# A change to a kernel

A Trainium2 kernel in raw Bass. Each change is traced through the code before it is run; then its result is given, and at the end why.

## The inputs

From the reference program:

~~~python
kernel_name = 'mk_gnn_resnorm_d4_gnn_r16_01fff4'
~~~

The reference program's inputs, by name, type and shape:

~~~text
x: float32 [6250, 128]
src: int32 [100000]
dst: int32 [100000]
edge_attr_3: float32 [100000, 3]
edge_weight: float32 [100000]
L0_gnn_W_att_w: float32 [128, 128]
L0_gnn_W_att_b: float32 [128]
L0_gnn_W1_w: float32 [128, 128]
L0_gnn_W1_b: float32 [128]
L0_gnn_W2_w: float32 [128, 128]
L0_gnn_W2_b: float32 [128]
L0_gnn_a: float32 [256, 1]
L1_gnn_Wq: float32 [128, 128]
L1_gnn_Wk: float32 [128, 128]
L1_gnn_Wv: float32 [128, 128]
L1_gnn_We: float32 [3, 4]
L1_gnn_Wo: float32 [128, 128]
L1_gnn_bo: float32 [128]
L1_gnn_Wm: float32 [256, 128]
L1_gnn_bm: float32 [128]
L2_gnn_We1: float32 [256, 64]
L2_gnn_be1: float32 [64]
L2_gnn_We2: float32 [64, 64]
L2_gnn_be2: float32 [64]
L2_gnn_Wn1: float32 [192, 128]
L2_gnn_bn1: float32 [128]
L2_gnn_Wn2: float32 [128, 128]
L2_gnn_bn2: float32 [128]
L3_gnn_W1: float32 [128, 128]
L3_gnn_b1: float32 [128]
L3_gnn_W2: float32 [128, 128]
L3_gnn_b2: float32 [128]
~~~

## The kernel

This version passes the check below. Parts that the changes do not touch are left out, as marked.

~~~python
import concourse.bass as bass
from concourse import mybir
from contextlib import ExitStack
F32 = mybir.dt.float32
BF16 = mybir.dt.bfloat16
I32 = mybir.dt.int32
U32 = mybir.dt.uint32
ALU = mybir.AluOpType
ACT = mybir.ActivationFunctionType
AX = mybir.AxisListType
P = 128
D = 128
N, E = 6250, 100000
ET = -(-E // P)
BT = 4
NT = -(-N // (P * BT)) * BT
NB = NT // BT
NP = NT * P
G = 4
RING = 4
USED = -(-N // P)
STEPS = -(-(ET + USED - 1) // (G * RING)) * G * RING
GROUPS = STEPS // G
ITERS = GROUPS // RING
SB = -(-STEPS // P)
COLS = SB * P
# ... lines 27 to 33 left out
AW = 132
H, HD = 4, 32
# ... lines 36 to 45 left out
class Chain:
    def __init__(self, eng, sem, base=0):
        self.eng, self.sem, self.base, self.n = eng, sem, base, 0
    def __call__(self, instruction):
        self.n += 1
        return instruction.then_inc(self.sem, 1)
    def wait(self):
        self.eng.wait_ge(self.sem, self.base + self.n)
# ... lines 54 to 63 left out
def build(nc, x, edge_i, edge_f, W_att_w, W_att_b, W1_w, W1_b, W2_w, W2_b, a_vec,
# ... lines 65 to 67 left out
    with ctx:
# ... lines 69 to 71 left out
        def sem(name, early_only=True):
            if early_only and early_sems is not None:
                early_sems.append(early.enter_context(nc.semaphore(name)))
                return early_sems[-1]
            return ctx.enter_context(nc.semaphore(name))
        def dram(name, shape):
            return nc.dram_tensor(name, shape, F32, kind="Internal").ap()
        t0 = dram("table_attention", [NP, 2 * D])
# ... lines 80 to 89 left out
        xs = sb("x_nodes", [P, NT, D])
# ... lines 91 to 93 left out
        arena = sb("arena", [P, NT * 3 * D // 2 + RING * G * 2 * D])
# ... lines 95 to 102 left out
        src_t = sb("src_t", [P, COLS], I32)
        dst_score = look[:, :, :].rearrange("p t c -> p (t c)")
# ... lines 105 to 126 left out
        ident = sb("ident", [P, P])
# ... lines 128 to 137 left out
        w_in = sb("w_in", [P, 3, D])
        a2 = sb("a2", [P, 2])
        ab = sb("ab", [P, 1])
        w0 = sb("w0", [P, AW])
        wad = sb("wad", [P, 4])
        b0 = sb("b0", [P, AW])
        w2T = sb("w2T", [P, D])
# ... lines 145 to 147 left out
        web = sb("web", [P, 3 * H])
# ... lines 149 to 158 left out
        wn2 = sb("wn2", [P, D])
        bn2b = sb("bn2b", [P, D])
        wg1 = sb("wg1", [P, D])
        wg2 = sb("wg2", [P, D])
        bg1c = sb("bg1c", [P, 1])
# ... lines 164 to 170 stand in the diff
        stat = sb("stat", [P, BT, 8])
        mv = sb("mv", [P, BT, 2])
        rs = sb("rs", [P, NT, 2 * H])
        top = sb("top", [1, 4])
        kv_row = ew[0:1, 0:ET]
        last_i = key[0:1, 0:ET].bitcast(I32)
# ... lines 177 to 183 stand in the diff
        keys = accf[:, 0:ET]
        one_row = accf[:, ET:2 * ET]
        src_f = accf[:, 2 * ET:2 * ET + COLS]
        attr = [hot[:, :, :, :].rearrange("p a b c -> p (a b c)").bitcast(F32)[:, 0:COLS],
                hotT[:, :, :].rearrange("p a b -> p (a b)").bitcast(F32)[:, 0:COLS],
                wide[:, :, :, :].rearrange("p a b c -> p (a b c)")[:, 0:COLS]]
        ok_row = wide[:, :, :, :].rearrange("p a b c -> p (a b c)")[:, COLS:2 * COLS]
# ... lines 191 to 203 left out
        bank = [pair[n // 2][:, (n % 2) * 512:(n % 2 + 1) * 512] for n in range(8)]
        tile_rows = ringf[:, 0:2 * COLS].bitcast(I32).rearrange("p (b e r) -> p b e r", b=SB, e=2)
# ... lines 206 to 221 left out
        rounds = sem("gather_rounds", False)
        gathered = [sem(f"gathered{g}", False) for g in range(RING)]
        conv_gathered = [sem(f"conv_gathered{g}", False) for g in range(CRING)]
        conv_count = [0] * CRING
        slots_out = sem("slots_out", False)
        gcount = [0]
        v, s_, t_, q_ = nc.vector, nc.scalar, nc.tensor, nc.gpsimd
        loaded_dst, loaded_w, loaded_x = sem("loaded_dst"), sem("loaded_w"), sem("loaded_x")
        iota_made, const_made = sem("iota_made"), sem("const_made")
        prep_v = sem("prep_vector")
        node_out, steps_got, keys_done, tiles_done = sem("node_out"), sem("steps_got"), sem("keys_done"), sem("tiles_done")
        rows_ready, rows_T, rows_kept = sem("rows_ready"), sem("rows_T"), sem("rows_kept")
        w_T, scratch_used, node_in = sem("w_T"), sem("scratch_used"), sem("node_in")
        tile_row_done, keys_T = sem("tile_row_done"), sem("keys_T")
# ... lines 236 to 241 stand in the diff
            def _(sp):
                with nc.allow_non_contiguous_dma(reason="last dst of each tile, columns of biases"):
                    sp.dma_start(last_i[:, :], edge_i[:, 2 * P - 1:2 * P].rearrange("t one -> one t")).then_inc(loaded_dst, 16)
                    def w(dst, src):
                        NW[0] += 16
# ... lines 247 to 258 stand in the diff
                    w(wq[:, :], Wq)
                    row(web[:, :], We.rearrange("c h -> (c h)"))
                    w(wo[:, :], Wo)
                    w(boc[:, :], bo.rearrange("(o one) -> o one", one=1))
                    w(wm[:, :, :], Wm.rearrange("(c p) o -> p c o", p=P))
                    row(bmb[:, :], bm)
# ... lines 265 to 271 left out
                    w(bn1c[:, :], bn1.rearrange("(o one) -> o one", one=1))
                    w(wn2[:, :], Wn2)
                    row(bn2b[:, :], bn2)
                    w(wg1[:, :], G1)
# ... lines 276 to 286 stand in the diff
                    sp.wait_ge(node_out, 16)
# ... lines 288 to 293 stand in the diff
                sp.wait_ge(slots_out, 16)
                sp.wait_ge(t0_filled, 16)
            @block.gpsimd
            def _(pool):
                q_.iota(iota_i[:, :], pattern=[[1, P]], base=0, channel_multiplier=0).then_inc(iota_made, 1)
                q_.iota(part_i[:, :], pattern=[[P, SB]], base=0, channel_multiplier=1).then_inc(iota_made, 1)
                q_.iota(src_i[0:1, 0:ET], pattern=[[1, ET]], base=0, channel_multiplier=0).then_inc(iota_made, 1)
                q_.memset(ident[:, :], 0.0).then_inc(iota_made, 1)
                q_.memset(pick_last[:, :], 0.0).then_inc(iota_made, 1)
# ... lines 303 to 308 left out
                for b in range(SB):
                    at = bass.IndirectOffsetOnAxis(ap=put_i[:, :, :].rearrange("p a b -> p (a b)")[:, b:b + 1].bitcast(U32), axis=0)
                    q_.indirect_dma_start(got_i[:, b, :], None, edge_i, at).then_inc(steps_got, 16)
                    q_.indirect_dma_start(got_f[:, b, :], None, edge_f, at).then_inc(steps_got, 16)
# ... lines 313 to 315 left out
            def _(dve):
                ch = Chain(dve, prep_v)
                v.memset(tile_rows[:, :, 0, :], 0)
                v.memset(tile_rows[:, :, 1, :], PAD_DST).then_inc(rows_cleared, 1)
# ... lines 320 to 334 left out
                v.tensor_add(kv_row[:, :], kv_row[:, :], junk[0:1, :, :].rearrange("p a b -> p (a b)")[:, 0:ET]).then_inc(tile_row_done, 1)
# ... lines 336 to 352 left out
                for m in (8 * CSLOTS, 4 * CSLOTS, 2 * CSLOTS, CSLOTS):
                    ch.wait()
                    ch(v.tensor_scalar(out=small[:, 3, SB:2 * SB], in0=slot, scalar1=float(m), scalar2=float(-m), op0=ALU.is_ge, op1=ALU.mult))
                    ch.wait()
# ... lines 357 to 362 stand in the diff
                ch(v.tensor_scalar(out=small[:, 0, 0:SB], in0=small[:, 2, 0:SB], scalar1=float(NT - 1), scalar2=None, op0=ALU.min))
                ch.wait()
                v.tensor_copy(part_i[:, :], small[:, 0, 0:SB]).then_inc(tiles_done, 1)
# ... lines 366 to 372 stand in the diff
                ch(v.tensor_scalar(out=pad_key, in0=tile_rows[:, :, 1, :], scalar1=float(1 << KEY_BITS), scalar2=KEY_PAD, op0=ALU.is_ge, op1=ALU.mult))
                ch(v.tensor_copy(sign_i[:, :], part[:, 0:1]))
                ch(v.memset(key[:, COLS:SORT], KEY_PAD))
                ch(v.tensor_scalar(out=part1[:, :], in0=part[:, :], scalar1=1.0, scalar2=None, op0=ALU.add))
                ch.wait()
                ch(v.tensor_tensor(out=keys_i, in0=keys_i, in1=tile_rows[:, :, 1, :], op=ALU.bitwise_or))
# ... lines 379 to 388 left out
                dve.wait_ge(steps_got, 32 * SB)
                ch(v.tensor_copy(got_if, got_i))
                ch.wait()
                for b in range(SB):
# ... lines 393 to 400 stand in the diff
                    ch(v.tensor_copy(rel[:, at], c0[:, P:2 * P]))
                    ch(v.tensor_copy(ew[:, at], c0[:, 2 * P:3 * P]))
                    ch(v.tensor_copy(attr[0][:, at], c0[:, 3 * P:4 * P]))
                    ch(v.tensor_copy(attr[1][:, at], c1[:, 0:P]))
                    v.tensor_copy(attr[2][:, at], c1[:, P:2 * P]).then_inc(rows_kept, 1)
                dve.wait_ge(rows_kept, SB)
# ... lines 407 to 409 left out
                ch(v.tensor_scalar(out=ok_row, in0=rel[:, :], scalar1=0.0, scalar2=None, op0=ALU.is_ge))
                ch.wait()
                ch(v.scalar_tensor_tensor(out=ok_row, in0=rel[:, :], scalar=float(P), in1=ok_row, op0=ALU.is_lt, op1=ALU.mult))
                ch.wait()
# ... lines 414 to 430 stand in the diff
                pe.wait_ge(tile_row_done, 1)
# ... lines 432 to 438 stand in the diff
                t_.matmul(bank[5][:, 2:4], ab[:, 0:1].to_broadcast([P, P]), a2[:, :], start=True, stop=True).then_inc(w_T, 1)
                pe.wait_ge(tiles_ready, 1)
# ... lines 441 to 457 stand in the diff
            return a.rearrange("p a b -> p (a b)")
        def arrived(eng, i, g):
            eng.wait_ge(gathered[g], 16 * G * (gcount[0] + i + 1))
        def place(k, g, placed, *columns):
            for now, every in columns + ((idx_now, src_i),):
                last = s_.copy(now[:, g * G:(g + 1) * G], every[:, bass.ds(k * G, G)])
            last.then_inc(placed, 1)
        def gather(pool, i, g, past, table, width, placed):
# ... lines 466 to 470 left out
            pool.sem_inc(rounds, 1)
# ... lines 472 to 492 left out
        def norm_stats(ch, y, var):
            ch.eng.sem_inc(rounds, 1)
# ... lines 495 to 497 left out
            ch.eng.sem_inc(rounds, 1)
# ... lines 499 to 507 left out
        def normalize(act, b, y, outs, factors_made):
            act.wait_ge(factors_made, b + 1)
            for u in range(BT):
                last = s_.activation(outs[u], y[:, u, :], ACT.Identity, scale=stat[:, u, 6:7], bias=stat[:, u, 7:8])
            return last
# ... lines 513 to 583 stand in the diff
        (sort_rows, sort_T, sort_kept, sort_written, sort_last, sort_lastB, sort_steps, sort_rel, sort_relT, sort_slots, sort_nodes,
         sort_out) = (sem(f"sort_{n}") for n in (
             "rows", "T", "kept", "written", "last", "last_spread", "steps", "rel", "rel_T", "slots", "nodes", "out"))
        sort_got = sem("sort_got", False)
        sort_rows_out = sem("sort_rows_out")
        rel_out = junk[:, 1, :].bitcast(BF16)[:, 0:COLS]
# ... lines 590 to 593 left out
        with nc.Block() as block:
            @block.vector
            def _(dve):
                regs = node_regs(dve, "l0_node", RING)
                now_at = [0]
                def sorting():
# ... lines 600 to 619 left out
                    def turn():
                        ch.wait()
                        turned.append((now_at[0], now, then))
                        dve.sem_inc(sort_rows, 1)
# ... lines 624 to 701 left out
                    v.tensor_tensor(out=then.rearrange("q (b p) -> q b p", **by_block), in0=last_i.rearrange("q (b p) -> q b p", **by_block),
                                    in1=iota[:, 1:1 + SORT // P].unsqueeze(2).to_broadcast([P, SORT // P, P]), op=ALU.add).then_inc(sort_last, 1)
# ... lines 704 to 757 left out
                def step(i, g, past, left):
                    k = i * RING + g
                    ch = Chain(dve, l0_v, 2 * k)
                    add = back(*later(i, g, -2)) if past >= 2 else lambda u: None
# ... lines 762 to 781 left out
                def back(i, g):
                    k = i * RING + g
                    nodes = nodes_of(dve, regs, g)
                    def add(u):
# ... lines 786 to 791 left out
                        v.tensor_add(here, here, bank[2 * (g % 2) + u // 2][:, (u % 2) * AW:(u % 2) * AW + D + 2]).then_inc(l0_acc[u], 1)
# ... lines 793 to 801 left out
                dve.sem_inc(l0_acc[G - 1], 2)
                load_nodes(dve, regs, 0, 0)
                unrolled(step_and_load)
                for g in range(RING - 2, RING):
                    add = back(ITERS - 1, g)
                    for u in range(G):
                        add(u)
                late["gathered"] = True
                next(sort, None)
            @block.gpsimd
            def _(pool):
                pool.wait_ge(t0_out, 16 * NB)
                edge_rounds(pool, lambda i, g, past, left: gather(pool, i, g, past, t0, D + 2, l0_placed))
                pool.wait_ge(sort_steps, 1)
                pool.wait_ge(sort_written, 16)
                for b in range(SB):
                    at = bass.IndirectOffsetOnAxis(ap=put_i[:, :, :].rearrange("p a b -> p (a b)")[:, b:b + 1].bitcast(U32), axis=0)
                    q_.indirect_dma_start(key[:, b * P:(b + 1) * P], None, sorted_dram, at).then_inc(sort_got, 16)
            @block.sync
            def _(sp):
                sp.wait_ge(sort_rows, len(turned))
                sp.dma_start(sorted_dram.rearrange("(p t) e -> p (t e)", p=P), turned[-1][1]).then_inc(sort_written, 16)
                with nc.allow_non_contiguous_dma(reason="step tables"):
                    sp.wait_ge(sort_nodes, 1)
                    sp.dma_start(step2_node_dram.rearrange("(b p) -> p b", p=P), part_i[:, :]).then_inc(sort_out, 16)
                    sp.wait_ge(sort_slots, 1)
                    sp.dma_start(step2_slot_dram.rearrange("(b p) -> p b", p=P), slot_i[:, :]).then_inc(sort_out, 16)
                sp.wait_ge(sort_rows_out, 1)
                sp.dma_start(rel2_dram.rearrange("(b p e) -> p b e", p=P, b=SB), rel_out.rearrange("p (b e) -> p b e", b=SB)).then_inc(sort_out, 16)
                sp.wait_ge(sort_out, 48)
            @block.scalar
            def _(act):
                turns = {at: (n, columns) for n, (at, _, columns) in enumerate(turned)}
                def keep_turned(n, columns):
                    for h in range(2):
                        act.wait_ge(sort_T, 2 * n + h + 1)
                        s_.copy(columns[:, h * 512:(h + 1) * 512], bank[4 + h]).then_inc(sort_kept, 1)
# ... lines 839 to 857 left out
            def _(pe):
                turns = {at: (n, rows) for n, (at, rows, _) in enumerate(turned)}
                def turn(n, rows):
                    pe.wait_ge(sort_rows, n + 1)
                    for b in range(SORT // P):
                        last = t_.transpose(pair[2][:, b * P:(b + 1) * P], rows[:, b * P:(b + 1) * P], ident[:, :])
                        if b % 4 == 3:
                            last.then_inc(sort_T, 1)
# ... lines 866 to 889 left out
        (n1_hn, n1_c, n1_mixed, n1_prod, n1_prodT, n1_prodT_kept, n1_mm, n1_xn, n1_xnT, n1_xnT_kept, n1_kv_mm, n1_q_mm, n1_kv_kept, n1_q0,
         n1_cx, t1_out, t1_free, n1_copied, n1_v, n1_deg, n1_dis, n1_var, n1_std) = (sem(f"n1_{n}") for n in (
             "hn", "c", "mixed", "prod", "prodT", "prodT_kept", "mm", "xn", "xnT", "xnT_kept", "kv_mm", "q_mm", "kv_kept", "q0",
             "c_x", "t1_out", "t1_free", "copied", "vector", "deg", "dis", "var", "std"))
        n1_factors = sem("n1_factors")
        N1 = 2 + NORM
        with nc.Block() as block:
            @block.vector
            def _(dve):
# ... lines 899 to 907 left out
                def batch(b, past, left):
# ... lines 909 to 912 left out
                    v.tensor_tensor(out=flat(tY), in0=bank[1][:, :], in1=flat(tC), op=ALU.add).then_inc(n1_mixed, 1)
# ... lines 914 to 942 left out
            def _(pe):
                def turn(b):
                    pe.wait_ge(n1_prod, b + 1)
                    for u in range(BT):
                        last = t_.transpose(bank[0][:, u * P:(u + 1) * P], tB[:, u, :], ident[:, :])
                    last.then_inc(n1_prodT, 1)
# ... lines 949 to 953 left out
                def project(b):
# ... lines 955 to 983 left out
            def _(act):
                def front(b):
                    act.wait_ge(n1_prodT, b + 1)
                    s_.copy(rT[:, 0, :], bank[0][:, :]).then_inc(n1_prodT_kept, 1)
# ... lines 988 to 991 left out
                def keys_values(b):
# ... lines 993 to 995 left out
                    s_.copy(flat(tKV[:, 2:4, :]), bank[4][:, :]).then_inc(n1_kv_kept, 1)
                def batch(b, past, left):
# ... lines 998 to 1003 left out
                    normalize(act, b, xs[:, tiles(b), :], [tN[:, u, :] for u in range(BT)], n1_factors).then_inc(n1_xn, 1)
# ... lines 1005 to 1009 left out
                    s_.copy(rT[:, 1, :], bank[2][:, :]).then_inc(n1_xnT_kept, 1)
                act.sem_inc(n1_kv_kept, 1)
# ... lines 1012 to 1019 left out
            def _(pool):
                def front(b, before=True):
# ... lines 1022 to 1024 left out
                    pool.sem_inc(rounds, 1)
                    q_.tensor_tensor(out=tC, in0=tA, in1=xs[:, tiles(b), :], op=ALU.add).then_inc(n1_cx, 1)
                    pool.wait_ge(n1_cx, b + 1)
                    q_.tensor_tensor(out=tC, in0=tC, in1=b2[:, :].unsqueeze(1).to_broadcast([P, BT, D]), op=ALU.add).then_inc(n1_c, 1)
                def batch(b, past, left):
# ... lines 1030 to 1032 left out
                    pool.sem_inc(rounds, 1)
                    q_.tensor_copy(xs[:, tiles(b), :], tN).then_inc(n1_copied, 1)
                pool.sem_inc(n1_copied, 1)
# ... lines 1036 to 1039 left out
            def _(sp):
                sp.sem_inc(t1_free, 1)
                with sp.Fori(0, NB) as b:
                    sp.wait_ge(n1_kv_kept, b + 2)
                    sp.dma_start(t1.rearrange("(t p) c -> p t c", p=P)[:, tiles(b), :], tKV).then_inc(t1_out, 16)
                    sp.wait_ge(t1_out, 16 * b + 16)
                    sp.sem_inc(t1_free, 1)
        (l1_placed, l1_away, l1_hot, l1_hotT, l1_hot_kept, l1_q, l1_gm, l1_gmT, l1_top, l1_topB, l1_neg, l1_p, l1_wide, l1_sum,
         l1_v) = (sem(f"l1_{n}") for n in (
             "placed", "away", "hot", "hotT", "hot_kept", "query", "group_max", "group_max_T", "top", "top_spread", "neg_top", "prob",
             "wide", "sum", "vector"))
        l1_acc = [sem(f"l1_acc{u}") for u in range(G)]
        TR, QB, MB, SUM = bank[0], (bank[1], bank[2]), bank[3], 4
        with nc.Block() as block:
            @block.gpsimd
            def _(pool):
                pool.wait_ge(t1_out, 16 * NB)
                edge_rounds(pool, lambda i, g, past, left: gather(pool, i, g, past, t1, 2 * D, l1_placed))
            @block.scalar
            def _(act):
# ... lines 1060 to 1064 left out
                def far_away(i, g, past):
# ... lines 1066 to 1069 left out
                    for u in range(G):
                        last = s_.activation(away[:, u * P:(u + 1) * P], iota[:, :], ACT.Abs, scale=-1.0,
                                             bias=rel_now[:, g * G + u:g * G + u + 1])
                    last.then_inc(l1_away, 1)
                def one_hot(i, g, past):
# ... lines 1075 to 1078 left out
                    s_.activation(flat(hotf[:, g, :, :]), away, ACT.Relu, scale=-1.0, bias=1.0).then_inc(l1_hot, 1)
# ... lines 1080 to 1082 left out
                def weights(i, g):
                    act.wait_ge(l1_neg, i * RING + g + 1)
                    s_.activation(wide[:, g, :, D:AW], lg[:, g, 1, :].rearrange("p (u h) -> p u h", u=G), ACT.Exp,
                                  bias=small[:, g, 1:2])
                    s_.activation(small[:, g, 2:3], small[:, (g - 1) % RING, 1:2], ACT.Exp, scale=-1.0,
                                  bias=small[:, g, 1:2]).then_inc(l1_p, 1)
# ... lines 1089 to 1109 left out
            def _(pe):
                regs = node_regs(pe, "l1_q")
                def turn(i, g):
                    pe.wait_ge(l1_hot, i * RING + g + 1)
                    for u in range(G):
                        last = t_.transpose(TR[:, u * P:(u + 1) * P], hotf[:, g, u, :], ident[:, :])
                    last.then_inc(l1_hotT, 1)
# ... lines 1117 to 1151 left out
            def _(dve):
                regs = node_regs(dve, "l1_node")
                L1 = 5
                def add(i, g, u, nodes):
# ... lines 1156 to 1224 left out
            def _(sp):
                for used in early_sems[0::4]:
                    sp.sem_clear(used)
            @block.scalar
            def _(act):
                for used in early_sems[1::4]:
                    act.sem_clear(used)
            @block.vector
            def _(dve):
                for used in early_sems[2::4]:
                    dve.sem_clear(used)
            @block.tensor
            def _(pe):
                for used in early_sems[3::4]:
                    pe.sem_clear(used)
# ... lines 1240 to 1250 left out
        with nc.Block() as block:
# ... lines 1252 to 1331 left out
            def _(pe):
                def turn(b):
                    pe.wait_ge(n2_staged, b + 1)
                    for u in range(BT):
                        last = t_.transpose(bank[2][:, u * P:(u + 1) * P], tX[:, u, :], ident[:, :])
                    last.then_inc(n2_xT, 1)
                    pe.wait_ge(n2_agg, b + 1)
                    for u in range(BT):
                        last = t_.transpose(bank[0][:, u * P:(u + 1) * P], tB[:, u, :], ident[:, :])
                    last.then_inc(n2_aggT, 1)
                def project(b):
                    pe.wait_ge(n2_aggT_kept, b + 1)
                    t_.matmul(bank[1][:, :], wo[:, :], rT[:, 0, :], start=True, stop=True).then_inc(n2_o_mm, 1)
# ... lines 1345 to 1438 left out
            def _(sp):
                sp.dma_start(step2_node, step2_node_dram[0:STEPS].rearrange("(one s) -> one s", one=1)).then_inc(n2_rows, 16)
                sp.dma_start(step2_slot, step2_slot_dram[0:STEPS].rearrange("(one s) -> one s", one=1)).then_inc(n2_rows, 16)
                sp.sem_inc(t2_free, 1)
                with sp.Fori(0, NB) as b:
                    sp.wait_ge(n2_e_kept, b + 1)
                    sp.dma_start(t2.rearrange("(t p) c -> p t c", p=P)[:, tiles(b), :], tT2).then_inc(t2_out, 16)
                    sp.wait_ge(t2_out, 16 * b + 16)
                    sp.sem_inc(t2_free, 1)
                sp.wait_ge(n2_rows, 32)
# ... lines 1449 to 1467 left out
        with nc.Block() as block:
# ... lines 1469 to 1471 left out
            def _(pool):
                def step(i, g, k):
                    pool.wait_ge(l2_placed, from_group(k, LAG))
                    landed(pool, i, g, k)
                    pool.sem_inc(rounds, 1)
                    for u in range(CG):
                        slot = g * CG + u
                        q_.indirect_dma_start(mlp_ring[:, slot * EH:(slot + 1) * EH], None, t2, bass.IndirectOffsetOnAxis(
                            ap=idx_now[:, slot:slot + 1].bitcast(U32), axis=0)).then_inc(conv_gathered[g], 16)
                pool.wait_ge(t2_out, 16 * NB)
                conv_rounds(pool, step, CTILE_GROUPS)
            @block.sync
            def _(sp):
                def rows(k, n):
                    sp.dma_start(rel_rows[:, n, :], rel2_dram[bass.ds(k * CG * P, 2 * CG * P)].partition_broadcast(P)).then_inc(l2_rel_in[n], 16)
                for n in range(2):
                    rows(2 * n, n)
                with sp.Fori(1, CSTEP_GROUPS // 4) as i:
                    for n in range(2):
                        sp.wait_ge(l2_hotT, i * 4 + 2 * n - 2)
                        rows(i * 4 + 2 * n, n)
# ... lines 1493 to 1526 left out
            def _(pe):
# ... lines 1528 to 1538 left out
                def turn(k, g):
                    pe.wait_ge(l2_s1, k + 1)
                    at_least(pe, l2_s1T_kept, k, 0)
                    pe.sem_inc(rounds, 1)
                    for u in range(CG // 2):
                        at = slice(u * P, (u + 1) * P)
                        last = t_.transpose(ST[:, at], junk[:, g % 2, at], ident[:, :])
                    last.then_inc(l2_s1T, 1)
# ... lines 1547 to 1580 left out
            def _(dve):
                first = [dve.alloc_register(f"l2_node{g}") for g in range(2)]
# ... lines 1583 to 1604 left out
                def add(k, g):
# ... lines 1606 to 1636 left out
            def _(sp):
                with sp.Fori(0, NB) as b:
                    sp.wait_ge(n3_t_kept, b + 1)
                    sp.dma_start(t3.rearrange("(t p) c -> p t c", p=P)[:, tiles(b), :], tab[:, tiles(b), 0:D]).then_inc(t3_out, 16)
                sp.wait_ge(slots_out, 16)
                sp.dma_start(step_slot, step_slot_dram[0:STEPS].rearrange("(one s) -> one s", one=1)).then_inc(n3_slots, 16)
                sp.wait_ge(t3_out, 16 * NB)
                sp.wait_ge(n3_slots, 16)
# ... lines 1645 to 1773 left out
        def convolution(name, table, table_out):
            placed, hot_made, summed, added = (sem(f"{name}_{n}") for n in ("placed", "hot", "sum", "acc"))
            with nc.Block() as block:
# ... lines 1777 to 1831 left out
                def _(dve):
                    first = [dve.alloc_register(f"{name}_node{g}") for g in range(2)]
# ... lines 1834 to 1878 left out
            def _(pe):
                with pe.Fori(0, NB) as b:
                    pe.wait_ge(n4_r, b + 1)
                    for u in range(BT):
                        last = t_.transpose(bank[0][:, u * P:(u + 1) * P], tB[:, u, :], ident[:, :])
                    last.then_inc(n4_rT, 1)
                    pe.wait_ge(n4_rT_kept, b + 1)
                    pe.wait_ge(n4_kept, b + 1)
                    for u in range(BT):
                        last = t_.matmul(bank[1][:, u * P:(u + 1) * P], rT[:, 0, u * P:(u + 1) * P], wg2[:, :], start=True, stop=True)
                    last.then_inc(n4_mm, 1)
            @block.scalar
            def _(act):
                with act.Fori(0, NB) as b:
                    act.wait_ge(n4_rT, b + 1)
                    s_.activation(rT[:, 0, :], bank[0][:, :], ACT.Relu, bias=bg1c[:, 0:1]).then_inc(n4_rT_kept, 1)
            @block.gpsimd
            def _(pool):
                pool.wait_ge(n4_own, NB)
                q_.memset(acc_all[:, :, :], 0.0)
            @block.sync
            def _(sp):
                sp.sem_inc(n4_kept, 1)
                with sp.Fori(0, NB) as b:
                    sp.wait_ge(n4_kept, b + 2)
                    sp.dma_start(t4.rearrange("(t p) c -> p t c", p=P)[:, tiles(b), :], tab[:, tiles(b), 0:D]).then_inc(t4_out, 16)
                sp.wait_ge(t4_out, 16 * NB)
# ... lines 1906 to 1931 left out
            def _(act):
                def batch(b, past, left):
                    if past:
                        act.wait_ge(n5_done, b)
                    root(act, b, n5_var, n5_std)
                    normalize(act, b, xs[:, tiles(b), :], [flat(tab[:, bass.ds(b * BT + u, 1), 0:D]) for u in range(BT)],
                              n5_factors).then_inc(n5_done, 1)
                batch_rounds(act, batch)
            @block.gpsimd
            def _(pool):
                def front(b):
                    q_.tensor_tensor(out=tC, in0=xs[:, tiles(b), :], in1=bg2[:, :].unsqueeze(1).to_broadcast([P, BT, D]),
                                     op=ALU.add).then_inc(n5_c, 1)
                def batch(b, past, left):
                    if left:
                        pool.wait_ge(n5_var, b + 1)
                        pool.sem_inc(rounds, 1)
                        front(b + 1)
                front(0)
                batch_rounds(pool, batch)
            @block.sync
            def _(sp):
                with sp.Fori(0, NB) as b:
                    sp.wait_ge(n5_done, b + 1)
                    sp.dma_start(out.rearrange("(t p) c -> p t c", p=P)[:, tiles(b), :], tab[:, tiles(b), 0:D]).then_inc(n5_out, 16)
                sp.wait_ge(n5_out, 16 * NB)
# ... lines 1958 to 1972 left out
              "edge_i": _np.concatenate([tiled(a["src"], 0), tiled(a["dst"], PAD_DST)], axis=1),
# ... lines 1974 to 1982 left out
~~~

## The check

Each version is built for the chip and then run in the instruction-level simulator with its race detector on. The run must end, and the outputs must be finite and agree with the reference within bounds. A version can fail by a data race, a semaphore race, a deadlock, NaN or inf, wrong values, a read of memory that it has not written, or a refusal by the build. The simulator fills memory that was never written with NaN and refuses most reads of bytes that still belong to an earlier tile.

## Change 1, to the kernel above

~~~diff
--- before.py
+++ after.py
@@ -164,7 +164,8 @@
         bg2 = sb("bg2", [P, D])
         ringf = ring[:, :, :].rearrange("p a b -> p (a b)")
         tA, tB, tC, tX, tN, tY = (ringf[:, n * BT * D:(n + 1) * BT * D].rearrange("p (t d) -> p t d", t=BT) for n in range(6))
-        tT0 = ringf[:, 6 * BT * D:6 * BT * D + BT * AW].rearrange("p (t c) -> p t c", t=BT)
+        T0_AT = 3 * COLS
+        tT0 = [ringf[:, T0_AT + n * BT * AW:T0_AT + (n + 1) * BT * AW].rearrange("p (t c) -> p t c", t=BT) for n in range(2)]
         tT2 = ringf[:, 6 * BT * D:6 * BT * D + BT * EH].rearrange("p (t c) -> p t c", t=BT)
         tKV = ringf[:, 6 * BT * D:8 * BT * D].rearrange("p (t d) -> p t d", t=BT)
         rT = hotf[:, :, :, :].rearrange("p a b c -> p a (b c)")
@@ -177,7 +178,7 @@
         tabf = tab[:, :, :].rearrange("p t c -> p (t c)")
         got_f = tabf[:, 0:SB * 4 * P].rearrange("p (b c) -> p b c", b=SB)
         lookf = look[:, :, :].rearrange("p t c -> p (t c)")
-        got_if = lookf[:, COLS:COLS + SB * 2 * P].rearrange("p (b c) -> p b c", b=SB)
+        got_if = arena[:, NT * D:NT * D + SB * 2 * P].rearrange("p (b c) -> p b c", b=SB)
         got_i = tabf[:, SB * 4 * P:SB * 6 * P].bitcast(I32).rearrange("p (b c) -> p b c", b=SB)
         bias = tabf[:, 0:COLS * H].rearrange("p (s h) -> p s h", h=H)
         accf = acc[:, :, :].rearrange("p t c -> p (t c)")
@@ -236,6 +237,10 @@
         sort_v, pick_made, t0_filled = sem("sort_vector"), sem("pick_made"), sem("t0_filled")
         rows_cleared, loaded_tiles, slots_done, tiles_ready, tiles_T = (
             sem("rows_cleared"), sem("loaded_tiles"), sem("slots_done"), sem("tiles_ready"), sem("tiles_T"))
+        tiles_kept = sem("tiles_kept")
+        loaded_first, w0_made = sem("loaded_first"), sem("w0_made")
+        x_T, xT_kept, t0_mm, t0_kept, score_mm, score_kept, t0_out, n0_v = (
+            sem(f"n0_{n}") for n in ("x_T", "xT_kept", "t0_mm", "t0_kept", "score_mm", "score_kept", "t0_out", "vector"))
         NW = [0]
         with nc.Block() as block:
             @block.sync
@@ -247,12 +252,19 @@
                         sp.dma_start(dst, src).then_inc(loaded_w, 16)
                     def row(dst, vec):
                         w(dst, vec.partition_broadcast(P))
-                    w(w_in[:, 0, :], W_att_w)
-                    w(w_in[:, 1, :], W1_w)
-                    w(w_in[:, 2, :], W2_w)
-                    w(a2[:, :], a_vec.rearrange("(c o) one -> o (c one)", c=2))
-                    w(ab[:, :], W_att_b.rearrange("(o one) -> o one", one=1))
-                    row(b0[:, 0:D], W1_b)
+                    def first(dst, src):
+                        sp.dma_start(dst, src).then_inc(loaded_first, 16)
+                    sp.wait_ge(rows_cleared, 1)
+                    for b in range(SB):
+                        n = min(P, ET - b * P)
+                        sp.dma_start(tile_rows[0:n, b, :, :].rearrange("p e r -> p (e r)"), edge_i[b * P:b * P + n, :]).then_inc(loaded_tiles, 16)
+                    first(w_in[:, 0, :], W_att_w)
+                    first(w_in[:, 1, :], W1_w)
+                    first(w_in[:, 2, :], W2_w)
+                    first(a2[:, :], a_vec.rearrange("(c o) one -> o (c one)", c=2))
+                    first(ab[:, :], W_att_b.rearrange("(o one) -> o one", one=1))
+                    first(b0[:, 0:D], W1_b.partition_broadcast(P))
+                    sp.dma_start(xs[:, :, :], x.rearrange("(t p) d -> p t d", p=P)).then_inc(loaded_x, 16)
                     row(b2[:, :], W2_b)
                     w(wkv[:, 0:D], Wk)
                     w(wkv[:, D:2 * D], Wv)
@@ -276,11 +288,6 @@
                     w(wg2[:, :], G2)
                     w(bg1c[:, :], g1b.rearrange("(o one) -> o one", one=1))
                     row(bg2[:, :], g2b)
-                    sp.dma_start(xs[:, :, :], x.rearrange("(t p) d -> p t d", p=P)).then_inc(loaded_x, 16)
-                    sp.wait_ge(rows_cleared, 1)
-                    for b in range(SB):
-                        n = min(P, ET - b * P)
-                        sp.dma_start(tile_rows[0:n, b, :, :].rearrange("p e r -> p (e r)"), edge_i[b * P:b * P + n, :]).then_inc(loaded_tiles, 16)
                     sp.dma_start(t0[:, AW:2 * D], x[:, AW - D:D]).then_inc(t0_filled, 16)
                     sp.wait_ge(tiles_done, 1)
                     sp.dma_start(step_node_dram.rearrange("(b p) -> p b", p=P), part_i[:, :]).then_inc(node_out, 16)
@@ -288,6 +295,10 @@
                     sp.dma_start(step_node[:, :], step_node_dram.rearrange("(one s) -> one s", one=1)).then_inc(node_in, 16)
                     sp.wait_ge(slots_done, 1)
                     sp.dma_start(step_slot_dram.rearrange("(b p) -> p b", p=P), slot_i[:, :]).then_inc(slots_out, 16)
+                for b in range(NB):
+                    sp.wait_ge(t0_kept, b + 1)
+                    sp.dma_start(t0.rearrange("(t p) c -> p t c", p=P)[:, b * BT:(b + 1) * BT, 0:AW], tT0[b % 2]).then_inc(t0_out, 16)
+                sp.wait_ge(t0_out, 16 * NB)
                 sp.wait_ge(loaded_x, 16)
                 sp.wait_ge(loaded_w, NW[0])
                 sp.wait_ge(node_in, 16)
@@ -357,6 +368,19 @@
                     ch(v.tensor_add(slot, slot, small[:, 3, SB:2 * SB]))
                 ch.wait()
                 v.tensor_copy(slot_i[:, :], slot).then_inc(slots_done, 1)
+                ch(v.memset(b0[:, D:D + 1], 1.0))
+                ch(v.memset(b0[:, D + 2:AW], 0.0))
+                ch(v.memset(w0[:, D:AW], 0.0))
+                ch.wait()
+                dve.wait_ge(w_T, 1)
+                ch(v.tensor_copy(w0[:, 0:D], bank[4][:, 0:D]))
+                ch(v.tensor_copy(w2T[:, :], bank[4][:, D:2 * D]))
+                ch(v.tensor_copy(w0[:, D + 1:D + 2], bank[5][:, 0:1]))
+                ch(v.tensor_copy(wad[:, 0:1], bank[5][:, 1:2]))
+                ch(v.tensor_copy(b0[:, D + 1:D + 2], bank[5][:, 2:3]))
+                ch(v.tensor_copy(wad[:, 1:2], bank[5][:, 3:4]))
+                ch.wait()
+                dve.sem_inc(w0_made, 1)
                 dve.wait_ge(loaded_tiles, 16 * SB)
                 v.tensor_copy(tile_rows_f.rearrange("p (b r) -> p b r", b=SB), tile_rows[:, :, 0, :]).then_inc(tiles_ready, 1)
                 ch.wait()
@@ -366,7 +390,7 @@
                 ch(v.tensor_scalar(out=small[:, 3, 0:SB], in0=small[:, 2, 0:SB], scalar1=float(P), scalar2=None, op0=ALU.mult))
                 dve.wait_ge(tiles_T, 1)
                 ch(v.tensor_copy(src_t[:, 0:512], bank[6][:, :]))
-                ch(v.tensor_copy(src_t[:, 512:COLS], bank[7][:, 0:COLS - 512]))
+                v.tensor_copy(src_t[:, 512:COLS], bank[7][:, 0:COLS - 512]).then_inc(tiles_kept, 1)
                 keys_i = key[:, 0:COLS].bitcast(I32).rearrange("p (b r) -> p b r", b=SB)
                 ch(v.tensor_scalar(out=keys_i, in0=tile_rows[:, :, 0, :], scalar1=KEY_BITS, scalar2=KEY_TOP,
                                    op0=ALU.logical_shift_left, op1=ALU.bitwise_or))
@@ -393,8 +417,17 @@
                     last = v.tensor_scalar(out=got_if[:, b, P:2 * P], in0=got_if[:, b, P:2 * P],
                                            scalar1=small[:, 3, b:b + 1], scalar2=None, op0=ALU.subtract)
                 last.then_inc(rows_ready, 1)
+                def t0_rows(b):
+                    dve.wait_ge(t0_mm, b + 1)
+                    if b >= 2:
+                        dve.wait_ge(t0_out, 16 * (b - 1))
+                    for j in range(2):
+                        last = v.tensor_add(tT0[b % 2][:, 2 * j:2 * j + 2, :], bank[5 + j][:, 0:2 * AW].rearrange("p (t c) -> p t c", t=2),
+                                            b0[:, :].unsqueeze(1).to_broadcast([P, 2, AW]))
+                    last.then_inc(t0_kept, 1)
                 for b in range(SB):
                     at = slice(b * P, (b + 1) * P)
+                    t0_rows(b)
                     dve.wait_ge(rows_T, b + 1)
                     c0, c1 = bank[2 * (b % 2)], bank[2 * (b % 2) + 1]
                     ch(v.tensor_copy(src_f[:, at], c0[:, 0:P]))
@@ -414,17 +447,21 @@
                 ch(v.tensor_scalar(out=ok_row, in0=ok_row, scalar1=-1.0, scalar2=BIG, op0=ALU.add, op1=ALU.mult))
                 ch(v.memset(neg_max[:, :], BIG))
                 v.memset(top[:, :], -BIG).then_inc(scratch_used, 1)
-                ch(v.memset(b0[:, D:D + 1], 1.0))
-                ch(v.memset(b0[:, D + 2:AW], 0.0))
-                ch(v.memset(w0[:, D:AW], 0.0))
-                ch.wait()
-                dve.wait_ge(w_T, 1)
-                ch(v.tensor_copy(w0[:, 0:D], bank[4][:, 0:D]))
-                ch(v.tensor_copy(w2T[:, :], bank[4][:, D:2 * D]))
-                ch(v.tensor_copy(w0[:, D + 1:D + 2], bank[5][:, 0:1]))
-                ch(v.tensor_copy(wad[:, 0:1], bank[5][:, 1:2]))
-                ch(v.tensor_copy(b0[:, D + 1:D + 2], bank[5][:, 2:3]))
-                ch(v.tensor_copy(wad[:, 1:2], bank[5][:, 3:4]))
+                t0_rows(SB)
+                t0_rows(SB + 1)
+                dve.wait_ge(loaded_w, NW[0])
+                ch.wait()
+                b = SB + 2
+                for c in range(3):
+                    for h in range(H):
+                        if c:
+                            ch.wait()
+                        ch(v.scalar_tensor_tensor(out=bias[:, 0:STEPS, h], in0=attr[c][:, 0:STEPS], scalar=web[:, c * H + h:c * H + h + 1],
+                                                  in1=bias[:, 0:STEPS, h] if c else ok_row[:, 0:STEPS], op0=ALU.mult, op1=ALU.add))
+                        if h % 2 and b < NB:
+                            t0_rows(b)
+                            b += 1
+                assert b == NB
                 ch.wait()
             @block.tensor
             def _(pe):
@@ -432,7 +469,7 @@
                 t_.matmul(bank[0][:, 0:512], ones[0:1, :], kv_row[:, 0:512], start=True, stop=True)
                 t_.matmul(bank[1][:, 0:ET - 512], ones[0:1, :], kv_row[:, 512:ET], start=True, stop=True).then_inc(keys_T, 1)
                 pe.wait_ge(const_made, 1)
-                pe.wait_ge(loaded_w, NW[0])
+                pe.wait_ge(loaded_first, 16 * 6)
                 t_.transpose(bank[4][:, 0:D], w_in[:, 1, :], ident[:, :])
                 t_.transpose(bank[4][:, D:2 * D], w_in[:, 2, :], ident[:, :])
                 t_.matmul(bank[5][:, 0:2], w_in[:, 0, :], a2[:, :], start=True, stop=True)
@@ -441,17 +478,54 @@
                 for b in range(SB):
                     last = t_.transpose(bank[6 + b // 4][:, b % 4 * P:(b % 4 + 1) * P], tile_rows_f[:, b * P:(b + 1) * P], ident[:, :])
                 last.then_inc(tiles_T, 1)
-                pe.wait_ge(rows_ready, 1)
-                for b in range(SB):
+                def turn(b):
+                    if b:
+                        pe.wait_ge(xT_kept, b)
+                    for u in range(BT):
+                        last = t_.transpose(bank[4][:, u * P:(u + 1) * P], xs[:, b * BT + u, :], ident[:, :])
+                    last.then_inc(x_T, 1)
+                def project(b):
+                    pe.wait_ge(xT_kept, b + 1)
+                    if b:
+                        pe.wait_ge(t0_kept, b)
+                    for u in range(BT):
+                        last = t_.matmul(bank[5 + u // 2][:, (u % 2) * AW:(u % 2 + 1) * AW],
+                                         rT[:, b % 2, u * P:(u + 1) * P], w0[:, :], start=True, stop=True)
+                    last.then_inc(t0_mm, 1)
+                def score(b):
+                    if b:
+                        pe.wait_ge(score_kept, b)
+                    t_.matmul(bank[7][:, :], wad[:, 0:1].to_broadcast([P, P]), rT[:, b % 2, :], start=True, stop=True).then_inc(score_mm, 1)
+                pe.wait_ge(w0_made, 1)
+                pe.wait_ge(tiles_kept, 1)
+                pe.wait_ge(loaded_x, 16)
+                turn(0)
+                for b in range(NB):
+                    project(b)
+                    if b + 1 < NB:
+                        turn(b + 1)
+                    score(b)
+                    if b < SB:
+                        if b == 0:
+                            pe.wait_ge(rows_ready, 1)
+                        if b >= 2:
+                            pe.wait_ge(rows_kept, b - 1)
+                        c0, c1 = bank[2 * (b % 2)], bank[2 * (b % 2) + 1]
+                        t_.transpose(c0[:, 0:P], got_if[:, b, 0:P], ident[:, :])
+                        t_.transpose(c0[:, P:2 * P], got_if[:, b, P:2 * P], ident[:, :])
+                        t_.transpose(c0[:, 2 * P:3 * P], got_f[:, b, 0:P], ident[:, :])
+                        t_.transpose(c0[:, 3 * P:4 * P], got_f[:, b, P:2 * P], ident[:, :])
+                        t_.transpose(c1[:, 0:P], got_f[:, b, 2 * P:3 * P], ident[:, :])
+                        t_.transpose(c1[:, P:2 * P], got_f[:, b, 3 * P:4 * P], ident[:, :]).then_inc(rows_T, 1)
+            @block.scalar
+            def _(act):
+                for b in range(NB):
+                    act.wait_ge(x_T, b + 1)
                     if b >= 2:
-                        pe.wait_ge(rows_kept, b - 1)
-                    c0, c1 = bank[2 * (b % 2)], bank[2 * (b % 2) + 1]
-                    t_.transpose(c0[:, 0:P], got_if[:, b, 0:P], ident[:, :])
-                    t_.transpose(c0[:, P:2 * P], got_if[:, b, P:2 * P], ident[:, :])
-                    t_.transpose(c0[:, 2 * P:3 * P], got_f[:, b, 0:P], ident[:, :])
-                    t_.transpose(c0[:, 3 * P:4 * P], got_f[:, b, P:2 * P], ident[:, :])
-                    t_.transpose(c1[:, 0:P], got_f[:, b, 2 * P:3 * P], ident[:, :])
-                    t_.transpose(c1[:, P:2 * P], got_f[:, b, 3 * P:4 * P], ident[:, :]).then_inc(rows_T, 1)
+                        act.wait_ge(score_mm, b - 1)
+                    s_.copy(rT[:, b % 2, :], bank[4][:, :]).then_inc(xT_kept, 1)
+                    act.wait_ge(score_mm, b + 1)
+                    s_.activation(dst_score[:, b * BT * P:(b + 1) * BT * P], bank[7][:, :], ACT.Identity, bias=wad[:, 1:2]).then_inc(score_kept, 1)
         def tiles(b):
             return bass.ds(b * BT, BT)
         def flat(a):
@@ -513,71 +587,6 @@
         def root(act, b, var, std):
             act.wait_ge(var, b + 1)
             s_.activation(stat[:, :, 6], mv[:, :, 1], ACT.Sqrt, bias=eps[:, 0:1]).then_inc(std, 1)
-        x_staged, x_T, xT_kept, t0_mm, t0_kept, score_mm, t0_out, t0_free, n0_v = (
-            sem(f"n0_{n}") for n in ("x_staged", "x_T", "xT_kept", "t0_mm", "t0_kept", "score_mm", "t0_out", "t0_free", "vector"))
-        SHARE = -(-STEPS // NB)
-        assert SHARE * NB <= COLS
-        with nc.Block() as block:
-            @block.gpsimd
-            def _(pool):
-                pool.sem_inc(x_T, 1)
-                with pool.Fori(0, NB) as b:
-                    pool.wait_ge(x_T, b + 1)
-                    pool.sem_inc(rounds, 1)
-                    q_.tensor_copy(tX[:, :, :], xs[:, tiles(b), :]).then_inc(x_staged, 1)
-            @block.tensor
-            def _(pe):
-                with pe.Fori(0, NB) as b:
-                    pe.wait_ge(x_staged, b + 1)
-                    for u in range(BT):
-                        last = t_.transpose(bank[0][:, u * P:(u + 1) * P], tX[:, u, :], ident[:, :])
-                    last.then_inc(x_T, 1)
-                    pe.wait_ge(xT_kept, b + 1)
-                    pe.wait_ge(t0_kept, b + 1)
-                    for u in range(BT):
-                        last = t_.matmul(bank[1 + u // 2][:, (u % 2) * AW:(u % 2 + 1) * AW],
-                                         rT[:, 0, u * P:(u + 1) * P], w0[:, :], start=True, stop=True)
-                    last.then_inc(t0_mm, 1)
-                    t_.matmul(bank[3][:, :], wad[:, 0:1].to_broadcast([P, P]), rT[:, 0, :], start=True, stop=True).then_inc(score_mm, 1)
-            @block.scalar
-            def _(act):
-                with act.Fori(0, NB) as b:
-                    act.wait_ge(x_T, b + 2)
-                    s_.copy(rT[:, 0, :], bank[0][:, :]).then_inc(xT_kept, 1)
-                    act.wait_ge(score_mm, b + 1)
-                    s_.activation(dst_score[:, bass.ds(b * BT * P, BT * P)], bank[3][:, :], ACT.Identity, bias=wad[:, 1:2])
-            @block.vector
-            def _(dve):
-                def biases(b):
-                    ch = Chain(dve, n0_v, 3 * H * b)
-                    cols = bass.ds(b * SHARE, SHARE)
-                    for h in range(H):
-                        ch(v.scalar_tensor_tensor(out=bias[:, cols, h], in0=attr[0][:, cols], scalar=web[:, h:h + 1],
-                                                  in1=ok_row[:, cols], op0=ALU.mult, op1=ALU.add))
-                    for c in (1, 2):
-                        ch.wait()
-                        for h in range(H):
-                            ch(v.scalar_tensor_tensor(out=bias[:, cols, h], in0=attr[c][:, cols],
-                                                      scalar=web[:, c * H + h:c * H + h + 1],
-                                                      in1=bias[:, cols, h], op0=ALU.mult, op1=ALU.add))
-                dve.sem_inc(t0_kept, 1)
-                with dve.Fori(0, NB) as b:
-                    dve.wait_ge(t0_mm, b + 1)
-                    dve.wait_ge(t0_free, b + 1)
-                    for j in range(2):
-                        last = v.tensor_add(tT0[:, 2 * j:2 * j + 2, :],
-                                            bank[1 + j][:, 0:2 * AW].rearrange("p (t c) -> p t c", t=2),
-                                            b0[:, :].unsqueeze(1).to_broadcast([P, 2, AW]))
-                    last.then_inc(t0_kept, 1)
-                    biases(b)
-            @block.sync
-            def _(sp):
-                sp.sem_inc(t0_free, 1)
-                with sp.Fori(0, NB) as b:
-                    sp.wait_ge(t0_kept, b + 2)
-                    sp.dma_start(t0.rearrange("(t p) c -> p t c", p=P)[:, tiles(b), 0:AW], tT0[:, :, :]).then_inc(t0_out, 16)
-                    sp.wait_ge(t0_out, 16 * b + 16)
-                    sp.sem_inc(t0_free, 1)
         l0_placed, l0_logit, l0_wide, l0_sum, l0_v, l0_p = (
             sem(f"l0_{n}") for n in ("placed", "logit", "wide", "sum", "vector", "prob"))
         l0_acc = [sem(f"l0_acc{u}") for u in range(G)]
~~~

### Trace

1. Hunks in order.
- `tT0` becomes two buffers in `ringf` from `T0_AT = 3*COLS`.
- `got_if` moves from `lookf` to `arena[:, NT*D:...]`.
- New semaphores `tiles_kept`, `loaded_first`, `w0_made`, `score_kept`; the n0 names move up.
- SP: `tile_rows` and `xs` load earlier, on `loaded_tiles` and `loaded_x`; the first six weights move to `loaded_first`; a loop of `t0` stores is added.
- DVE: the w0/b0 build moves up; the second `src_t` copy increments `tiles_kept`; `t0_rows` and the bias loop are added.
- PE: `turn`, `project`, `score` on banks 4, 5/6 and 7, with row transposes on banks 0-3.
- ACT: new body writing `rT` and `dst_score`.
- The old n0 block is deleted.

2. Numbers. N=6250 gives NB=13 and NT=52. ET=782, USED=49, STEPS=832, SB=7, COLS=896. `ringf` holds 4*4*256=4096 columns. `tT0` takes 2688..3216 and 3216..3744, inside the ring. `tile_rows` takes 0..1792, disjoint. The owner of 1792..2688 is on left-out lines.

3. `got_if` covers arena columns 6656..8448 of 14080. `dst_score` has 13*512=6656 columns, so moving `got_if` out of `look` is what lets ACT write scores while PE still transposes `got_if`. The arena's other views are left out. The ring tail of 4096 columns would begin at 9984, above 8448.

4. Loads. Could `tile_rows` be overwritten by the DVE memsets? SP has `sp.wait_ge(rows_cleared, 1)`, which follows both memsets on DVE. PE now waits `loaded_first` for 96; exactly six `first` calls give 96, so this is a full total. `web` is read by DVE after `dve.wait_ge(loaded_w, NW[0])`, at a trace point where DVE's body is built after SP's, so the total is complete. `b0[:, 0:D]` is loaded under `loaded_first`; DVE reaches it through `w_T`, which PE raises after waiting for 96. The DVE memsets touch columns D and D+2 up, apart from the load.

5. w0 build. DVE reads banks 4 and 5 after `w_T`, then `ch.wait()` and `sem_inc(w0_made, 1)`. PE waits for `w0_made` before `turn(0)` overwrites bank 4 or `project(0)` bank 5. Banks 6 and 7 held the tile transposes. `tiles_kept` rides on the second copy and the first copy precedes it on a FIFO engine, so `project(0)` into 6 and `score(0)` into 7 are held. Banks 0 and 1 start their row transposes after `rows_ready`, which is late in DVE's stream.

6. PE and ACT by hand. b=0: ACT waits x_T 1, copies bank 4 to rT[0], and waits score_mm 1. PE `project(0)` waits xT_kept 1; `turn(1)` waits xT_kept 1; `score(0)` is free. b=1: ACT waits x_T 2 and fills rT[1]; PE waits xT_kept 2 and t0_kept 1, and `score(1)` waits score_kept 1. b=2: ACT waits score_mm 1 before rewriting rT[0]; matmuls complete in program order, so `project(0)` and `score(0)` have both read it. b=12: `turn(13)` is skipped by `b + 1 < NB`. Bank 4 is guarded by xT_kept, 5/6 by t0_kept, 7 by score_kept. Whether rT[1] shares bytes with a live view is on left-out lines.

7. Can it deadlock? DVE raises `rows_ready` before `t0_rows(0)`. PE's b=0 transposes need only that. DVE `t0_rows(1)` needs `project(1)`, which needs t0_kept 1, already given. PE b=2 needs rows_kept 1; DVE gave that before `t0_rows(1)`. SP reaches its stores after `tiles_done` and `slots_done`, both earlier in DVE than `t0_rows`. Trips: 0..6 in the row loop, then 7 and 8, then `b = 9`; `h % 2` is true six times, and four calls bring b to 13, meeting `assert b == NB`. No cycle shows.

8. Bias. `bias` takes `tabf` 0..3584, the bytes of `got_f`. PE's last read of `got_f` is under rows_T 7, which DVE waited for. The `ok_row` chain is closed by `ch.wait()` after `t0_rows(8)`. For c=1, each h is preceded by `ch.wait()`, covering the c=0 write.

9. The reuse of `tT0`. DVE: `if b >= 2: dve.wait_ge(t0_out, 16 * (b - 1))`. SP: for each b, `sp.wait_ge(t0_kept, b + 1)` then `sp.dma_start(...).then_inc(t0_out, 16)`, with no wait on `t0_out` inside the loop. What is in flight when DVE wants to write `tT0[0]` for b=2? DVE already raised t0_kept to 2 in `t0_rows(1)`, so SP may have issued store 0 and store 1. DVE's wait is `t0_out >= 16`. Store 0 may have given 8 and store 1 another 8, so the wait passes while store 0 still reads part of `tT0[0]`.

10. Does some other wait order the two stores? Store 1 needs only t0_kept 2. `t0_rows(1)` waits for t0_mm 2 and nothing on `t0_out`. PE's waits in its loop are on xT_kept, t0_kept, score_kept, rows_ready, rows_kept. Same-queue issue is no closure: the Trainium skill's "DMA: Bandwidth & Descriptors" states that completion is not FIFO per issuing engine and that two DMAs in flight sharing one semaphore can satisfy the earlier one's count with the later one's increments; it asks for one semaphore per in-flight slot. The same holds at b=3 (wait 32 with store 2 possibly out) through b=12 (wait 176 with store 11 possibly out).

11. Removed waits. The old SP loop had `sp.wait_ge(t0_out, 16 * b + 16)` before `sp.sem_inc(t0_free, 1)`, so only one store was ever outstanding. That left with the block. The final `sp.wait_ge(t0_out, 16 * NB)` waits for the whole 208 and is sound, as is the Pool's; neither helps the partial waits.

12. The second `src_t` copy left the `ch` count. Later chained DVE operations complete after it on a FIFO queue, and `ch.wait()` precedes the bitwise_or, so readers after that are covered. The immediate readers are left out.

13. Weighing. The hang, bank and bias questions close on printed lines. The unclosed one is `t0_out`: partial-total waits met by increments of two unordered DMAs. A race on `tT0` bytes is its consequence, but the ambiguous wait comes first. The forecast is a semaphore race at DVE's `wait_ge(t0_out, 16)` for b=2.

Verdict before the run: it fails with a semaphore race (chance of passing: 17 in 100).

### Result

The version failed with a semaphore race.

~~~text
SemaphoreRace: DVE (I-317) waits for semaphore $153 n0_t0_out >= 16, which can be met by SP (I-99) (incremented it to 16) and also by SP (I-101) (incremented it to 32): on hardware the wait may pass after either.
~~~

## Trying a fix

Steps 9 to 11 found this fault: DVE's `n0_t0_out >= 16` is the b = 2 wait, SP (I-99) is store 0 and SP (I-101) is store 1. Store b must follow full completion of store b - 1; waiting in SP's loop keeps the total of 208 for later waits.

~~~diff
--- before.py
+++ after.py
@@ -298,4 +298,6 @@
                 for b in range(NB):
                     sp.wait_ge(t0_kept, b + 1)
+                    if b:
+                        sp.wait_ge(t0_out, 16 * b)
                     sp.dma_start(t0.rearrange("(t p) c -> p t c", p=P)[:, b * BT:(b + 1) * BT, 0:AW], tT0[b % 2]).then_inc(t0_out, 16)
                 sp.wait_ge(t0_out, 16 * NB)
~~~

At b = 2 DVE counts store 0's 16, and store 1's increments are now ordered after those; each later b repeats this. SP waits only for stores already issued, so no new cycle arises, and both buffers of `tT0` remain in use. The total stays 208. The remaining risk is a fault that the first message hid, likely an overlap of `tT0`, `rT`, `got_if` or `dst_score` with a view on left-out lines, now that the old block boundary is gone. Chance of passing: 72 in 100.

The patched version passed the check.

The run confirms that one store out at a time removes the semaphore race and that no second fault shows in the check; the patched version was not run on a chip. It cures the fault with more order than needed. "Store b must follow full completion of store b - 1" is too strong: one semaphore per buffer would also do. Both `tT0` buffers stay, but the overlap of two stores is given up.

## Why change 1 failed

The rule that decides is in the Trainium skill's "DMA: Bandwidth & Descriptors": increments of two in-flight DMAs on one semaphore mix, so a partial count does not tell which of them has landed. A chip would be exposed too: DVE could overwrite `tT0[0]` while store 0 still reads it (not run). Before the change, `sp.wait_ge(t0_out, 16 * b + 16)` before `sp.sem_inc(t0_free, 1)` kept one store out.

The trace in hindsight. Steps 9 and 10 decided it, and step 11 correctly found the lost one-at-a-time wait. Recounted, 13 batches, `tT0` at 2688..3216 and 3216..3744, and a wait of 176 at b=12 with store 11 possibly out all hold. Steps 2, 3, 6 and 12 left doubts resting on left-out lines (other views of the ring, the arena and `rT`, and the readers of `src_t`). The patched version passes with those lines unchanged, which settles them for the check, though not for a chip.

To carry over. When DMAs that share one semaphore are no longer issued one at a time, as in a store loop that goes from one buffer to two, check whether a wait for fewer than all the increments of the DMAs in flight can be met partly by a DMA that it does not mean. If it can, give each buffer its own semaphore or order the DMAs.
